# A change to a kernel

A Trainium2 kernel in Tile. Each change is traced through the code before it is run; then its result is given, and at the end why.

## The inputs

From the reference program:

~~~python
kernel_name = 'mk_conv_preact_d2_conv_nhwc128_bc8a62'
~~~

The reference program's inputs, by name, type and shape:

~~~text
x: float32 [1, 256, 256, 128]
L0_conv_kv_x: float32 [1, 256, 256, 128]
L0_conv_bias1: float32 [1, 1, 4, 256, 256]
L0_conv_bias2: float32 [1, 256, 1, 1, 256]
L0_conv_wq: float32 [128, 128]
L0_conv_wk: float32 [128, 128]
L0_conv_wv: float32 [128, 128]
L0_conv_wg: float32 [128, 128]
L0_conv_bg: float32 [128]
L0_conv_wo: float32 [128, 128]
L0_conv_bo: float32 [128]
L1_conv_norm1_w: float32 [1]
L1_conv_norm1_b: float32 [1]
L1_conv_kqv_wr: float32 [3, 1, 8, 16, 8]
L1_conv_kqv_wi: float32 [3, 1, 8, 16, 8]
L1_conv_kqv_bias: float32 [3, 8]
L1_conv_kqv_sw: float32 [3, 8, 1]
L1_conv_kqv_sb: float32 [3, 8]
L1_conv_p_wr: float32 [8, 1, 32, 16]
L1_conv_p_wi: float32 [8, 1, 32, 16]
L1_conv_p_bias: float32 [1]
L1_conv_p_sw: float32 [1, 8]
L1_conv_p_sb: float32 [1]
L1_conv_attn_norm_w: float32 [1]
L1_conv_attn_norm_b: float32 [1]
L1_conv_norm2_w: float32 [4]
L1_conv_norm2_b: float32 [4]
L1_conv_mix_wr: float32 [2, 4, 4, 32, 16]
L1_conv_mix_wi: float32 [2, 4, 4, 32, 16]
L1_conv_mix_bias: float32 [2, 4]
L1_conv_mix_sw: float32 [2, 4, 4]
L1_conv_mix_sb: float32 [2, 4]
L1_conv_mon_w: float32 [4]
L1_conv_mon_b: float32 [4]
~~~

## The kernel

This version passes the check below. Parts that the changes do not touch are left out, as marked.

~~~python
import math
from contextlib import ExitStack
import numpy as np
import concourse.bass as bass
import concourse.tile as tile
from concourse import mybir
from concourse.masks import make_identity
FP = mybir.dt.float32
AF = mybir.ActivationFunctionType
ALU = mybir.AluOpType
AX = mybir.AxisListType
ENG = mybir.EngineType
PSUM = bass.MemoryType.PSUM
DRAM = bass.MemoryType.DRAM
P = 128
# ... lines 16 to 32 left out
def group_stats(nc, pool, psum, mv, gavg, tag):
    mr = pool.tile([P, 2], FP, tag=tag + "_mr", name=tag + "_mr")
    ps = psum.tile([P, 512], FP, tag="a", name=tag + "_ps")
    nc.tensor.matmul(ps[:, 0:1], gavg, mv[:, 0:1], start=True, stop=True)
    nc.scalar.copy(mr[:, 0:1], ps[:, 0:1])
# ... lines 38 to 44 left out
    nc.scalar.copy(gv, ps2[:, 0:1])
# ... lines 46 to 68 left out
        ps = psum.tile([P, 512], FP, tag="a", name=tag + "_ps")
# ... lines 70 to 80 left out
def layer0(tc, I, C, ident, x1d, U, Q2, mv2, groups):
# ... lines 82 to 84 left out
    with ExitStack() as ctx:
# ... lines 86 to 94 left out
        rows = Rows(tc, I, rctx, x1d, U, Q2, mv2, wT, bg, adft, bad, ident)
        steps = rows.run()
        next(steps)
        with tc.tile_pool(name="l0p", bufs=2) as pp, tc.tile_pool(
            name="l0pp", bufs=4, space=PSUM
        ) as ps_p:
# ... lines 101 to 107 left out
            for b in range(NB):
                xb = room[:, 2048 * (1 + b % 5) : 2048 * (2 + b % 5)].rearrange("p (n c) -> p n c", c=P)
                nc.sync.dma_start(xb, xr[b])
                for t in range(4):
                    ps = ps_p.tile([P, 512], FP, tag="a", name=f"xps_{b}_{t}")
                    for k in range(4):
                        nc.tensor.transpose(ps[:, k * P : (k + 1) * P], xb[:, 4 * t + k, :], ident)
                    nc.vector.bn_stats(stats[:, b * 4 + t, :], ps)
                if b == 2:
# ... lines 117 to 119 left out
                    for n in ("wq", "wk", "wv", "wg", "wo"):
# ... lines 121 to 123 left out
                        nc.tensor.transpose(ps[:, 0:P], w, ident)
# ... lines 125 to 127 left out
                        else:
                            nc.scalar.copy(wT[n], ps[:, 0:P])
                    for k, share in ((1, late / NB), (0, 1 - late / NB)):
                        nc.gpsimd.tensor_scalar(gavg[:, k], gavg[:, 0], share, None, ALU.mult)
                if b == 8:
                    rows.prepare(pp, ps_p)
# ... lines 134 to 150 left out
            rows.load(0)
            rows.load(1)
            last = pp.tile([P, 2], FP, name="mv1", bufs=1)
            with tc.manual_schedule(engines={ENG.PE, ENG.Activation, ENG.DVE, ENG.Pool}):
# ... lines 155 to 170 left out
                rows.fold(ps, mr, "wq")
                next(steps)
                rows.fold(ps, mr, "wg")
# ... lines 174 to 176 left out
        with tc.tile_pool(name="l0f", bufs=1) as fp, tc.tile_pool(
            name="l0fp", bufs=1, space=PSUM
        ) as ps_f, tc.tile_pool(name="l0fg", bufs=1, space=PSUM) as ps_g:
# ... lines 180 to 194 left out
            with tc.If(again > 0):
                layer0_general(tc, I, ident, x1d, U, Q2, wT, mr, bg, adft)
# ... lines 197 to 199 left out
def row_sums(nc, U, Q2, mv2, k):
    t = slice(32 * k, 32 * k + 32)
    nc.vector.tensor_reduce(mv2[:, k, 0:1], U[:, 0, t], AX.X, ALU.add)
    nc.vector.tensor_reduce(mv2[:, k, 1:2], Q2[:, t], AX.X, ALU.add)
class Rows:
    def __init__(self, tc, I, ctx, x1d, U, Q2, mv2, wT, bg, adft, bad, ident):
        self.tc, self.I, self.ctx, self.x1d, self.U, self.Q2 = tc, I, ctx, x1d, U, Q2
        self.wT, self.bg, self.adft = wT, bg, adft
        self.bad, self.ident, self.mv2 = bad, ident, mv2
# ... lines 209 to 220 left out
        self.rows, self.raw = {}, {}
# ... lines 222 to 231 left out
    def prepare(self, bp, ps_b):
        nc, I, ident = self.tc.nc, self.I, self.ident
# ... lines 234 to 239 left out
        for h in range(4):
            ps = ps_b.tile([P, 512], FP, tag="a", name=f"b1ps_{h}")
            for c in range(2):
                for j in range(2):
                    nc.tensor.transpose(
                        ps[:, (2 * c + j) * P : (2 * c + j + 1) * P], b1n[:, h, j, c * P : (c + 1) * P], ident
# ... lines 246 to 249 left out
        ps = ps_b.tile([P, 512], FP, tag="a", name="b2ps")
        for c in range(2):
            for j in range(2):
                nc.tensor.transpose(
                    ps[:, (2 * c + j) * P : (2 * c + j + 1) * P], b2n[:, j, c * P : (c + 1) * P], ident
                )
        nc.scalar.copy(self.b2T.rearrange("p c s -> p (c s)"), ps)
    def load(self, g):
        nc = self.tc.nc
        t = self.ld.tile([P, 2, 16, 32], FP, tag="xk", name=f"xk_{g}")
        for k, src in enumerate((self.x, self.kv)):
            pieces = src[2 * g : 2 * g + 2].rearrange("s (b t) c -> t (s b) c", t=32)
            for a in range(4):
                ch = slice(32 * a, 32 * a + 32)
                nc.sync.dma_start(t[ch, k], pieces[:, :, ch])
        self.raw[g] = t
    def run(self):
        tc, NS = self.tc, self.NS
        nc = tc.nc
        ctx, wT, rows, raw = self.ctx, self.wT, self.rows, self.raw
        b1T, b2T, bad = self.b1T, self.b2T, self.bad
        first = ctx.enter_context(tc.tile_pool(name="l0w1", bufs=2))
        ps_a = ctx.enter_context(tc.tile_pool(name="l0a", bufs=4, space=PSUM))
        pairs = {}
        turned = first.tile([P, 6, 512], FP, name="turned", bufs=1)
        def by_columns(out, w, src, start=True, stop=True):
            for h in range(4):
                hd = slice(32 * h, 32 * h + 32)
                nc.tensor.matmul(out[hd], w[:, hd], src, start=start, stop=stop)
        def row(s):
            return pairs[s // 2], slice(256 * (s % 2), 256 * (s % 2) + 256)
# ... lines 281 to 289 left out
        def keys(s):
            p, q = row(s)
            ps = ps_a.tile([P, 512], FP, tag="a", name=f"qk_{s}")
            rows[s] = {"qk": ps}
            by_columns(ps[:, 256:512], wT["wk"], p["kvT"][:, q])
        def project(s):
            p, q = row(s)
            if s not in rows:
                keys(s)
            r = rows[s]
            ps = r.pop("qk")
            by_columns(ps[:, 0:256], self.wn["wq"], p["xT"][:, q])
            r["qkT"] = first.tile([P, 512], FP, tag="qkT", name=f"qkT_{s}")
            nc.scalar.activation(r["qkT"], ps, AF.Identity, bias=self.qb)
        def values(g):
# ... lines 305 to 308 left out
            p["v"] = first.tile([P, 4, P], FP, tag="v", name=f"v_{g}")
            nc.scalar.copy(p["v"].rearrange("p c d -> p (c d)"), ps)
# ... lines 311 to 318 left out
        def scores(s):
            r = rows[s]
            qkT = r["qkT"]
            sc = [ps_s.tile([P, 2, 512], FP, tag=f"s{hp}", name=f"sc_{s}_{hp}") for hp in range(2)]
            for c in range(2):
                for h in range(4):
                    p = slice(32 * h, 32 * h + 32)
# ... lines 326 to 340 left out
        def weigh(s):
            r = rows[s]
            for hp, sc in enumerate(r.pop("sc")):
# ... lines 344 to 355 left out
        def attend(s):
            r = rows.pop(s)
            p, q = row(s)
            ps = ps_a.tile([P, 512], FP, tag="a", name=f"av_{s}")
            for c in range(2):
                for h in range(4):
                    hd = slice(32 * h, 32 * h + 32)
# ... lines 363 to 383 left out
        def store(g):
# ... lines 385 to 387 left out
            for a in range(4):
                ch = slice(32 * a, 32 * a + 32)
                nc.sync.dma_start(pieces[:, :, ch], t[ch])
        def back(g, ps, rows=(0, 1)):
# ... lines 392 to 394 left out
            for s in rows:
                for k in (2 * s, 2 * s + 1):
                    nc.tensor.transpose(ps[:, k * P : (k + 1) * P], p["xT"][:, k * P : (k + 1) * P], self.ident)
                nc.scalar.copy(
# ... lines 399 to 415 left out
        def spectrum(g):
# ... lines 417 to 423 left out
            nc.scalar.copy(
# ... lines 425 to 436 left out
        with tc.manual_schedule(engines={ENG.PE, ENG.Activation, ENG.DVE, ENG.Pool, ENG.SP}):
            values(0)
            turn(1)
            for i in range(0, NS + 1):
# ... lines 441 to 450 left out
                if 0 <= i < NS:
                    exp = rows[i].pop("exp")
# ... lines 453 to 499 left out
def layer0_general(tc, I, ident, x1d, U, Q2, wT, mr, bg, adft):
# ... lines 501 to 503 left out
    with ExitStack() as ctx:
# ... lines 505 to 514 left out
        with tc.For_i(0, NS, 1) as s:
# ... lines 516 to 523 left out
            for j in range(2):
                nc.tensor.transpose(ps[:, j * P : (j + 1) * P], xt[:, j, :], ident)
                nc.tensor.transpose(ps[:, 256 + j * P : 256 + (j + 1) * P], kt[:, j, :], ident)
# ... lines 527 to 549 left out
            for hp in range(2):
# ... lines 551 to 553 left out
                for j in range(2):
                    for hh in range(2):
                        r = slice(32 * (2 * hp + hh), 32 * (2 * hp + hh) + 32)
# ... lines 557 to 571 left out
                for c in range(2):
                    ps = ps_a.tile([P, 512], FP, tag="a", name=f"g_pt{hp}{c}")
                    for k in range(4):
                        nc.tensor.transpose(ps[:, k * P : (k + 1) * P], e[:, k, c * P : (c + 1) * P], ident)
# ... lines 576 to 598 left out
            for j in range(2):
                nc.tensor.transpose(ps[:, j * P : (j + 1) * P], x1[:, j, :], ident)
# ... lines 601 to 605 left out
            nc.scalar.copy(sq, ps[:, 0:256])
# ... lines 607 to 609 left out
def layer1(tc, I, C, ident, x1d, upool, U, Q2, groups, out):
    nc = tc.nc
    NT, H, W = 256, 256, 128
    L = lambda n: I["L1_conv_" + n]
    with ExitStack() as ctx:
        keep = ctx.enter_context(tc.tile_pool(name="keep", bufs=1))
        dram = ctx.enter_context(tc.tile_pool(name="dram", bufs=1, space=DRAM))
        def load_const(pool, name, view=None):
            src = C[name] if view is None else view
            t = pool.tile(list(src.shape), FP, name="k_" + name)
            nc.sync.dma_start(t, src)
# ... lines 621 to 627 left out
        def synth_modes(pool, psum, Z, T, Gd, tag, spare=None, turned=False, chunk=None, ptag="s", gts=None, queues=None,
                        Z0=None):
            both = 512 // T == 4
            for c in range(4) if chunk is None else (chunk,):
                for part in range(1 if both else 2):
# ... lines 633 to 635 left out
                    for ri in range(2) if both else (part,):
                        for jp in range(2):
                            k = 2 * ri + jp if both else jp
                            for i in range(2):
                                for f in range(4):
                                    q = slice(32 * f, 32 * f + 32)
# ... lines 642 to 666 left out
                    for f in range(4):
                        (nc.vector.tensor_copy if f % 2 else nc.scalar.copy)(gt[:, f, :], ps[f])
# ... lines 669 to 680 left out
        head = yctx.enter_context(tc.tile_pool(name="head", bufs=1))
        acol = head.tile([P, 2, 2], FP, name="acol")
# ... lines 683 to 687 left out
        sp = gctx.enter_context(tc.tile_pool(name="sp", bufs=1))
        wp = gctx.enter_context(tc.tile_pool(name="wp", bufs=3))
        psa = gctx.enter_context(tc.tile_pool(name="psa", bufs=3, space=PSUM))
        psg = gctx.enter_context(tc.tile_pool(name="psg", bufs=1, space=PSUM))
        bs1 = load_const(sp, "bsyn")
        at = load_const(sp, "atmean")
# ... lines 694 to 707 left out
        for i, n in enumerate(("kqv_sw", "kqv_sb", "kqv_bias")):
            src = L(n) if i else L(n)[:, :, 0]
            nc.sync.dma_start(hs[:, i, :], src.rearrange("a o -> (a o)").partition_broadcast(P))
# ... lines 711 to 714 left out
        al = sp.tile([P, NT], FP, name="al")
# ... lines 716 to 721 left out
        with tc.manual_schedule(engines=COMPUTE):
# ... lines 723 to 726 left out
            def tokens():
# ... lines 728 to 739 left out
                nc.scalar.copy(mub, ps[:, 0:NT])
# ... lines 741 to 762 left out
                nc.vector.tensor_mul(al, r, n)
                nc.vector.tensor_scalar(al, al, n1[:, 0:1], None, ALU.mult)
                yield
                nc.vector.tensor_mul(be, mub, al)
# ... lines 767 to 769 left out
                for k, src in enumerate((al, be)):
                    for t in range(2):
                        c = (2 * t + k) * P
                        nc.tensor.transpose(ps[:, c : c + P], src[:, t * P : (t + 1) * P], ident)
                nc.scalar.copy(acol.rearrange("p t k -> p (t k)"), ps[:, ::P])
# ... lines 775 to 779 left out
                for i in range(3):
                    nc.vector.tensor_scalar(dg[:, i, :], ident, mrs[:, i : i + 1], None, ALU.mult)
# ... lines 782 to 784 left out
                nc.scalar.copy(rwb, ps[:, P : 2 * P])
                nc.scalar.activation(mrs[:, 0:1], mask, AF.Exp)
                nc.vector.tensor_tensor(bsy, bs1, ps[:, 2 * P : 3 * P], ALU.mult)
                nc.vector.scalar_tensor_tensor(bsy, ps[:, 0:P], at, bsy, ALU.mult, ALU.add)
                yield
            pw, kw, vl = {}, {}, {}
            def weights(k, r):
                def prep512(src, n, sym, dst, name):
                    w = wp.tile([n, 512], FP, tag="w512", name=name + "_w", bufs=2)
                    nc.sync.dma_start(w, src)
# ... lines 795 to 798 left out
                    for c in range(4):
                        nc.tensor.transpose(
                            ps[:, c * n : (c + 1) * n],
                            wt[:, 4 * c : 4 * c + 4, :].rearrange("n g f -> n (g f)"), ident[0:n, 0:n],
# ... lines 803 to 818 left out
                nc.tensor.transpose(ps[:, 0:24], w, ident[0:24, 0:24])
# ... lines 820 to 872 left out
                nc.vector.tensor_add(Wi, Wi, tmp)
                nc.vector.tensor_tensor(tmp, vl["i"], pswb, ALU.mult)
                nc.vector.tensor_add(Wi, Wi, tmp)
                nc.vector.tensor_scalar(nWi, Wi, -1.0, None, ALU.mult)
                yield
            def lows():
                for q in range(0, 8, 2):
                    ps = psa.tile([P, 512], FP, tag="a", name=f"xtps_{q}")
                    for h in range(2):
                        for k in range(2):
                            for j in range(4):
                                f1 = 4 * (q + h) + j
                                f1 -= 32 if f1 >= 16 else 0
                                n = abs(f1)
                                o = ps[32 * j : 32 * j + 32, h * NT : (h + 1) * NT]
                                if f1 == 0:
                                    if k == 0:
                                        nc.tensor.matmul(o, cdft[:, 0, :], Dlo[:, 0, :], start=True, stop=True)
                                else:
                                    kind = (2 if f1 > 0 else 3) if k else 1
                                    nc.tensor.matmul(
                                        o, cdft[:, kind, :], Dlo[:, 2 * n - 1 + k, :], start=(k == 0), stop=(k == 1)
                                    )
                    nc.scalar.copy(XT[:, q : q + 2, :].rearrange("p q t -> p (q t)"), ps)
                    if q == 2:
                        nc.vector.tensor_scalar(xe, XT[0:32, 2, :], wxe, None, ALU.mult)
                    yield
                ps = psa.tile([P, 512], FP, tag="a", name="xlps")
                for r in range(2):
                    for s in range(4):
                        for k in range(2):
                            for i in range(4):
                                f = 4 * i + s
                                f1 = f if f < 8 else f - 16
                                n = abs(f1)
                                o = ps[32 * i : 32 * i + 32, r * NT : (r + 1) * NT]
                                if f1 == 0:
                                    if k == 0:
                                        nc.tensor.matmul(o, cxlo[:, r, 0, s, :], Dlo[:, 0, :], start=True, stop=False)
                                else:
                                    kind = (2 if f1 > 0 else 3) if k else 1
                                    nc.tensor.matmul(
                                        o, cxlo[:, r, kind, s, :], Dlo[:, 2 * n - 1 + k, :],
                                        start=(s == 0 and k == 0), stop=(s == 3 and k == 1),
                                    )
                        if s == 1:
                            yield
                    nc.vector.scalar_tensor_tensor(
                        Xlo[:, r, :], ps[:, r * NT : (r + 1) * NT], wlo[:, 0:1], al, ALU.mult, ALU.mult
                    )
                    yield
                nc.vector.scalar_tensor_tensor(
                    Xlo[0:1, 0, :], be[0:1, :], wlo[0:1, 0:1], Xlo[0:1, 0, :], ALU.mult, ALU.add
                )
                nc.vector.tensor_copy(Xlo[:, 2, :], Xlo[:, 1, :])
                nc.vector.memset(Xlo[0:1, 2, :], 1.0)
                nc.vector.tensor_copy(Xlo[0:1, 1, :], Xlo[0:1, 0, :])
                yield
            ks = [1, 2, 0] + list(range(3, 32))
            gps = [psg.tile([P, NT], FP, name="gps_0"), psg.tile([P, P], FP, name="gps_1")]
            D = {}
            def modes(k):
                ps = psa.tile([P, 512], FP, tag="d", name=f"dps_{k}")
                for hf in range(2):
                    f = 64 * hf + 2 * k
                    last = f == 126
                    nc.tensor.matmul(
                        ps[64 * hf : 64 * hf + 64, :], bdft[:, 0, :], U[:, f : f + 2, :],
                        start=True, stop=not last,
                    )
                    if last:
                        nc.tensor.matmul(ps[64:128, NT:], bdft[:, 1, :], U[:, 128, :], start=False, stop=True)
                D[k] = wp.tile([P, 2, NT], FP, tag="D", name=f"D_{k}")
                d = D[k].rearrange("p a t -> p (a t)")
                if k < 8:
                    nc.vector.tensor_scalar(d, ps, mask, None, ALU.mult)
                else:
                    nc.vector.tensor_copy(d, ps)
                    if k == 8:
                        nc.vector.memset(D[k][0:15, 0, :], 0.0)
# ... lines 953 to 964 stand in the diff
            next(streams[0][1])
            for n, k in enumerate(ks):
                if n + 2 < 32:
                    modes(ks[n + 2])
                for a in range(2):
                    gram(D[k][:, a, :], D[k][:, a, :], n == 0 and a == 0, False)
                for first, stream in streams:
                    if n >= first:
                        next(stream, None)
            for _, stream in streams:
# ... lines 975 to 992 stand in the diff
            wsyn = load_const(late, "wsyn")
            esyn = load_const(late, "esyn")
            bfwd = load_const(late, "bfwd")
            efwd = load_const(late, "efwd")
            om0 = late.tile([P, 2], FP, name="om0")
            mpT = late.tile([P, 2, NT], FP, name="mpT")
            for t in range(2):
                for b in range(2):
                    ps = psa.tile([P, 512], FP, tag="a", name=f"fvps_{t}_{b}")
                    for q in range(4):
                        nc.tensor.transpose(
                            ps[:, q * P : (q + 1) * P], XT[:, 4 * b + q, t * P : (t + 1) * P], ident
                        )
                    nc.scalar.copy(
                        FV[:, t, :, :, 16 * b : 16 * b + 16].rearrange("p r g f -> p (r g) f"),
                        ps.rearrange("p (f x) -> p x f", x=32),
                    )
                nc.vector.tensor_scalar(
                    Tm[:, t].rearrange("p r g f -> p (r g f)"),
                    FV[:, t].rearrange("p r g f -> p (r g f)"), acol[:, t, 0:1], None, ALU.mult,
                )
                nc.vector.tensor_add(Tm[:, t, 0, 0, 0:1], Tm[:, t, 0, 0, 0:1], acol[:, t, 1:2])
            nc.gpsimd.memset(om0[:, 1:2], 2.0)
            nc.gpsimd.tensor_copy(om0[:, 0:1], wsyn[:, 1:2])
        gctx.close()
        NB = 2048
        x1v = x1d.rearrange("(a p) h w -> p a (h w)", p=P)
        xp = yctx.enter_context(tc.tile_pool(name="xp", bufs=2))
        def load_x1(a, u):
            t = xp.tile([P, 2, NB // 2], FP, tag="xt", name=f"xt_{a}_{u}", bufs=3)
            for sc in range(2):
                nc.sync.dma_start(t[:, sc], x1v[:, sc, u * NB // 2 : (u + 1) * NB // 2])
            return t
        xts = {(0, u): load_x1(0, u) for u in range(3)}
        par = _Held(tc.tile_pool(name="spb", bufs=1))
        same4 = load_const(par.pool, "same4")
        sel4 = load_const(par.pool, "sel4")
        ch4 = par.pool.tile([4, 6], FP, name="ch4")
        for i, src in enumerate(
            (L("norm2_w"), L("norm2_b"), L("mix_sb")[0], L("mix_sb")[1], L("mon_w"), L("mon_b"))
        ):
            nc.sync.dma_start(ch4[:, i : i + 1], src.unsqueeze(1))
        an = sp3.tile([P, 2], FP, name="an")
        nc.sync.dma_start(an[:, 0:1], L("attn_norm_w").partition_broadcast(P))
        nc.sync.dma_start(an[:, 1:2], L("attn_norm_b").partition_broadcast(P))
        s4 = par.pool.tile([4, 2, 4], FP, name="s4")
        for l in range(2):
            with nc.allow_non_contiguous_dma(reason="16 elements"):
                nc.sync.dma_start(s4[:, l], L("mix_sw")[l].rearrange("o i -> i o"))
        sp = hctx.enter_context(tc.tile_pool(name="sp2", bufs=1))
        wp = hctx.enter_context(tc.tile_pool(name="wp2", bufs=2))
        psa = hctx.enter_context(tc.tile_pool(name="psa2", bufs=4, space=PSUM))
        psg0 = hctx.enter_context(tc.tile_pool(name="psg0", bufs=4, space=PSUM))
        pT, pr, kf = {}, {}, {}
        mT = sp.tile([P, 2, NT], FP, name="mT")
        Z = sp.tile([P, 4, 2, NT], FP, name="Z")
        def features(o):
            t = wp.tile([P, 2, NT], FP, tag="qt", name=f"qt_{o}")
            kf[o] = wp.tile([P, 2, NT], FP, tag="kf", name=f"kf_{o}")
            nc.scalar.activation(t[:, 0, :], Xlo[:, 1, :], AF.Identity, scale=pim[:, o : o + 1])
            nc.scalar.activation(t[:, 1, :], Xlo[:, 0, :], AF.Identity, scale=npim[:, o : o + 1])
            nc.vector.scalar_tensor_tensor(
                kf[o][:, 0, :], Xlo[:, 0, :], prm[:, o : o + 1], t[:, 0, :], ALU.mult, ALU.add
            )
            nc.vector.scalar_tensor_tensor(
                kf[o][:, 1, :], Xlo[:, 1, :], am[:, o : o + 1], t[:, 1, :], ALU.mult, ALU.add
            )
        def products(o):
            ps = psa.tile([P, 512], FP, tag="a", name=f"sps_{o}")
            for t in range(2):
                for r in range(2):
                    nc.tensor.matmul(
                        ps[:, t * NT : (t + 1) * NT], Xlo[:, 2 * r, t * P : (t + 1) * P], kf[o][:, r, :],
                        start=(r == 0), stop=(r == 1),
                    )
            return ps
        def softmax(o, ps):
            p = pr[o] = wp.tile([P, 2, NT], FP, tag="pr", name=f"pr_{o}", bufs=3)
            st = wp.tile([P, 4], FP, tag="st", name=f"st_{o}")
            p1 = p.rearrange("p t s -> p (t s)")
            nc.vector.scalar_tensor_tensor(
                p1, G.rearrange("p t s -> p (t s)"), hq[:, 0, o : o + 1], ps, ALU.mult, ALU.add
# ... lines 1075 to 1084 left out
        def turn_p(o):
            ps = psa.tile([P, 512], FP, tag="a", name=f"ptps_{o}")
            for sc in range(2):
                for t in range(2):
                    nc.tensor.transpose(
                        ps[:, sc * NT + t * P : sc * NT + (t + 1) * P], pr[o][:, t, sc * P : (sc + 1) * P], ident
                    )
            pT[o] = wp.tile([P, 2, NT], FP, tag="pT", name=f"pT_{o}")
            nc.scalar.copy(pT[o].rearrange("p s t -> p (s t)"), ps)
# ... lines 1094 to 1120 left out
        with tc.manual_schedule(engines=COMPUTE):
# ... lines 1122 to 1145 left out
            for sc in range(2):
                nc.vector.tensor_scalar(mpT[:, sc, :], mT[:, sc, :], acol[:, sc, 0:1], None, ALU.mult)
                d = mpT[:, sc, sc * P : (sc + 1) * P]
                nc.vector.tensor_add(d, d, ident)
# ... lines 1150 to 1153 left out
            for sc in range(2):
                nc.tensor.matmul(
                    ps[0:1, 0:NT], acol[:, sc, 1:2], mT[:, sc, :], start=(sc == 0), stop=(sc == 1)
# ... lines 1157 to 1164 left out
            nc.scalar.copy(m1[0:1, :], ps[0:1, NT:])
# ... lines 1166 to 1197 left out
        def image(ps, gs, bs, rows=range(4)):
            for k, n in enumerate(rows):
                for j in range(4):
                    q = slice(32 * j, 32 * j + 32)
                    nc.tensor.matmul(
                        ps[j][:, k * W : (k + 1) * W], gs[q, n, :], bs[q, :],
                        start=False, stop=(k == len(rows) - 1),
                    )
        def skip(ps, src, blk, stop):
            parts = src if isinstance(src, list) else [src]
            for k, part in enumerate(parts):
                n = slice(k * 4 // len(parts), (k + 1) * 4 // len(parts))
                for j in range(4):
                    for i in range(4):
                        r, o = slice(32 * i, 32 * i + 32), slice(32 * (i ^ j), 32 * (i ^ j) + 32)
# ... lines 1213 to 1216 left out
        def load_modes(gs, Gd, b, tt=None):
            for j in range(4):
                q = slice(32 * j, 32 * j + 32)
# ... lines 1220 to 1239 left out
        sp = sp3
        hstat = sp.tile([P, 64, 6], FP, name="hstat")
        ystat = sp.tile([P, 2, 64, 6], FP, name="ystat")
        with tc.tile_pool(name="psb", bufs=4, space=PSUM) as psa:
# ... lines 1244 to 1269 left out
            def tile(self, name):
                return self.pool.tile([P, 512], FP, tag=self.tag, name=name)
# ... lines 1272 to 1289 left out
        def y_blocks(a, psum, lo, hi, also=None):
            tt = slice(a * P, (a + 1) * P)
# ... lines 1292 to 1330 left out
        class Sums:
            def __init__(self, wp):
                self.wp, self.tiles = wp, []
            def __call__(self, u, xt):
# ... lines 1335 to 1343 left out
                px = slice(u * HB, (u + 1) * HB)
# ... lines 1345 to 1350 left out
        def mix_modes(mk, acc, F, l, tag, cs):
            T, G, n = P, P // 4, len(cs)
            cs = slice(cs[0], cs[0] + n)
# ... lines 1354 to 1358 left out
            def products(k):
                made = mk("m", [P, 4, G, 4], f"{tag}m_{cs.start}_{k}")
                for q in range(of):
# ... lines 1362 to 1364 left out
                    (nc.gpsimd if n < 4 and (k + q) % 3 == 2 else nc.vector).tensor_tensor(
                        made[:, q * n : (q + 1) * n], bc(f, 3, 4), bc(w, 2, G), ALU.mult
# ... lines 1367 to 1369 left out
            for k in range(0, 16, of):
# ... lines 1371 to 1374 left out
                for q in range(of):
                    i, x, r, dst = steps[k + q]
                    nc.tensor.matmul(
                        acc[dst][:, cs.start * T : cs.stop * T], ident, now[:, q * n * T : (q + 1) * n * T],
                        start=(i == 0 and x == 0), stop=(i == 3 and x == 1),
                    )
        def mixed(mk, acc, tag):
            by_c = [z.rearrange("p (c t) -> p c t", c=4) for z in acc]
            Z = mk("f", [P, 4, 2, P], tag + "Z")
            nc.scalar.copy(Z[:, :, 0, :], by_c[0])
# ... lines 1385 to 1391 left out
        def norm(wp, mk, psum, h, sq, tag):
# ... lines 1393 to 1404 left out
            nc.vector.tensor_scalar(dg, ident, left, None, ALU.mult)
# ... lines 1406 to 1411 left out
        def first_modes(a, wp, mk, psum, gts):
            h = halves[a]
            F = mk("F", [P, 4, 2, P], f"F0_{a}")
# ... lines 1415 to 1433 left out
            nc.vector.tensor_scalar(dg[:, 0, :], ident, rho, None, ALU.mult)
            nc.vector.tensor_scalar(dg[:, 1, :], ident, sig, None, ALU.mult)
# ... lines 1436 to 1452 left out
            for c in range(4):
# ... lines 1454 to 1459 left out
                if c == 1:
# ... lines 1461 to 1464 left out
                    nc.tensor.matmul(ps[:, 256:257], ident, ch[:, 2:3], start=False, stop=True)
                    nc.vector.tensor_copy(h.col[:, 13:14], ps[:, 256:257])
                    turned = mk("m", [P, 4, P], f"turned_{a}")
                    for j in range(4):
                        t = turned[:, j].rearrange("k (b d x) -> k b d x", b=2, d=2)
                        nc.vector.tensor_copy(
                            t[:, :: (-1 if j & 2 else 1), :: (-1 if j & 1 else 1)],
                            ident.rearrange("k (b d x) -> k b d x", b=2, d=2),
# ... lines 1473 to 1479 left out
        def first_images(a, wp, yp, psk, pst, first=None):
# ... lines 1481 to 1498 left out
            def add_w(b):
# ... lines 1500 to 1503 left out
                for s in todo:
                    px = slice(s * HB, (s + 1) * HB)
                    nc.scalar.activation(t[:, px], hb[b][:, px], AF.Identity, scale=h.col[:, 3:4])
                for s in todo:
                    px = slice(s * HB, (s + 1) * HB)
                    nc.gpsimd.tensor_tensor(t[:, px], t[:, px], ys.pop((b, s)), ALU.add)
                    nc.gpsimd.dma_start(wd[:, b * NB + s * HB : b * NB + (s + 1) * HB], t[:, px])
            if first is None:
                load(0)
            else:
                ys[0], gss[0] = first
# ... lines 1515 to 1517 left out
            for b in range(17):
# ... lines 1519 to 1533 left out
                if b > 0:
                    turned = by_turn(hb[b - 1])
                    hT = {}
                    for j in (1, 2, 3, 0):
                        ps = pst.tile(f"htps_{a}_{b}_{j}")
                        for n in range(4):
                            nc.tensor.transpose(ps[:, n * P : (n + 1) * P], turned[:, j, n, :], ident)
                        t = hT[j] = wp.tile([P, 512], FP, tag="hT", name=f"hT_{a}_{b}_{j}", bufs=4)
                        if j == 0:
                            (nc.scalar.copy if a else nc.vector.tensor_copy)(t, ps)
# ... lines 1544 to 1555 left out
                if b > 0:
# ... lines 1557 to 1564 left out
                    nc.scalar.copy(yA, psA)
# ... lines 1566 to 1570 left out
        def turned_blocks(h):
            for i in range(4):
                r = slice(32 * i, 32 * i + 32)
# ... lines 1574 to 1594 left out
        def second_modes(a, wp, mk, psum, gts, yts):
            h = halves[a]
            F = mk("F", [P, 4, 2, P], f"F1_{a}")
# ... lines 1598 to 1633 left out
            for k, t in enumerate(mix_modes(mk, acc, F, 1, f"z{a}", range(0, 2))):
# ... lines 1635 to 1667 left out
        class LastModes:
            def __init__(self, op):
                self.op = op
            def load(self):
                tile = lambda tag, bufs, n, name: xp.tile([P, 2, n], FP, tag=tag, name=name, bufs=bufs)
                rows = halves[1].Yd.rearrange("h (r f) t -> h r (f t)", r=2)
                self.low = [tile("xt", 3, 1024, f"YT0_{k}") for k in range(2)]
                for k in range(2):
                    nc.sync.dma_start(self.low[k], rows[0:P, :, 1024 * k : 1024 * k + 1024])
                self.high = [tile("yt", 2, 512, f"YT1_{k}") for k in range(2)] + [tile("xt", 3, 1024, "YT1_2")]
                at = (slice(0, 512), slice(512, 1024), slice(1024, 2048))
                for lo, hi in ((0, 96), (96, P)):
                    for t, c in zip(self.high, at):
                        nc.sync.dma_start(t[lo:hi], rows[P + lo : P + hi, :, c])
# ... lines 1682 to 1687 left out
            def synth(self, c, banks, gt, engines):
                Z = self.Z
                for ri in range(2):
                    for jp in range(2):
                        k = 2 * ri + jp
                        for i in range(2):
                            for f in range(4):
                                q = slice(32 * f, 32 * f + 32)
# ... lines 1696 to 1700 left out
                for f in range(4):
                    (nc.vector.tensor_copy if engines[f] else nc.scalar.copy)(gt[:, f, :], banks[f])
# ... lines 1703 to 1710 left out
            def run(self, psq, o1):
# ... lines 1712 to 1714 left out
                F = op.tile([P, 4, 2, P], FP, tag="ya", name="F1_1", bufs=2)
# ... lines 1716 to 1733 left out
                for k in range(2):
                    nc.scalar.copy(
# ... lines 1736 to 1739 left out
                G = P // 4
                def group(k, n):
                    made = xp.tile([P, 2, 2, G, 4], FP, tag="gs", name=f"z1m_{k}_{n}", bufs=3)
                    pool = n % 3 == 2
                    for q in range(2):
                        i, (x, r, dst) = n // 2, ((0, "r", 0), (1, "n", 0), (0, "i", 1), (1, "r", 1))[2 * (n % 2) + q]
                        src = F[:, 2 * k : 2 * k + 2] if pool else fw[k]
                        f = src[:, :, x, :].rearrange("p c (g i) -> p c g i", i=4)[:, :, :, i]
                        w = mixw[r][:, 2 * k : 2 * k + 2, 16 + 4 * i : 20 + 4 * i]
                        (nc.gpsimd if pool else nc.vector).tensor_tensor(
                            made[:, q], bc(f, 3, 4), bc(w, 2, G), ALU.mult
                        )
                    for q in range(2):
                        nc.tensor.matmul(
                            acc[k][:, n % 2].rearrange("p c t -> p (c t)"), ident,
# ... lines 1755 to 1768 left out
                for r in range(2):
                    nc.scalar.copy(Z[:, 1, r, :], acc[0][:, r, 1])
# ... lines 1771 to 1783 left out
                nc.scalar.copy(Z[:, 2:4, 0, :], acc[1][:, 0])
# ... lines 1785 to 1799 left out
                nc.vector.tensor_scalar(dg, ident, left, None, ALU.mult)
# ... lines 1801 to 1821 left out
        def output(a, b, gs, w, psk):
# ... lines 1823 to 1831 left out
            for s in range(2):
                px = slice(b * NB + s * HB, b * NB + (s + 1) * HB)
# ... lines 1834 to 1854 left out
        class Output1:
            def __init__(self, op):
                self.op, self.ld, self.w, self.blocks = op, {}, {}, {}
            def load(self, k):
                px = slice(k * HB, (k + 1) * HB)
# ... lines 1860 to 1901 left out
        with tc.manual_schedule(engines=COMPUTE | {ENG.SP}):
            with tc.tile_pool(name="psy", bufs=8, space=PSUM) as psy:
# ... lines 1904 to 1909 left out
            with tc.tile_pool(name="mp0", bufs=1) as wp:
# ... lines 1911 to 1914 left out
            with tc.tile_pool(name="hp0", bufs=2) as wp:
                run(first_images(0, wp, xp, bq, br))
            with tc.tile_pool(name="mp1", bufs=1) as wp:
# ... lines 1918 to 1928 left out
                for k, _ in enumerate(iter(lambda: next(m0), None)):
# ... lines 1930 to 1942 left out
            with tc.tile_pool(name="hp1", bufs=2) as hp:
# ... lines 1944 to 1959 left out
            with tc.tile_pool(name="mpq3", bufs=1, space=PSUM) as psq:
                last.run(psq, o1)
            with tc.tile_pool(name="opk1", bufs=8, space=PSUM) as psk:
                o1.run(Banks(psk, "k"))
def constants():
# ... lines 1965 to 1977 left out
    cols = []
    for lo, hi in ((0, 8), (8, 16), (16, 33)):
        cols += [(0, f) for f in range(lo, hi)] + [(1, f) for f in range(max(lo, 1), min(hi, 32))]
    q = 8192.0 ** 0.25
    b = np.zeros((2, W, 64))
    for k, (sin, f) in enumerate(cols):
# ... lines 1984 to 1989 left out
    for k, (sin, f) in enumerate(cols[:31]):
# ... lines 1991 to 2057 left out
def conv_preact_d2(tc, I, C, out):
    nc = tc.nc
    NT, H, W = 256, 256, 128
    with tc.tile_pool(name="top", bufs=1) as top, tc.tile_pool(name="x1p", bufs=1, space=DRAM) as xd:
        ident = top.tile([P, P], FP, name="ident")
        make_identity(nc, ident)
        x1d = xd.tile([NT, H, W], FP, name="x1d")
        held = _Held(tc.tile_pool(name="up", bufs=1, side="right"))
        U = held.pool.tile([P, 129, NT], FP, name="U")
# ... lines 2067 to 2069 left out
        layer0(tc, I, C, ident, x1d, U, Q2, mv2, g2)
        layer1(tc, I, C, ident, x1d, held, U, Q2, g2, out)
# ... lines 2072 to 2079 left out
def kernel(**inputs):
# ... lines 2081 to 2088 left out
    I = {n: dram_in(f"in_{n}_dram", inputs[n]) for n in _INS}
    C = {n: dram_in(f"const_{n}_dram", a) for n, a in constants().items()}
# ... lines 2091 to 2095 left out
~~~

## The check

Each version is built for the chip and then run in the instruction-level simulator with its race detector on. The run must end, and the outputs must be finite and agree with the reference within bounds. A version can fail by a data race, a semaphore race, a deadlock, NaN or inf, wrong values, a read of memory that it has not written, or a refusal by the build. The simulator fills memory that was never written with NaN and refuses most reads of bytes that still belong to an earlier tile. Tile gives a tile its slot at its first write; tiles of one tag take their slots in the order in which the code first writes them, while other ready work may be reordered; a deadlock over slots is found when the kernel is built.

## Change 1, to the kernel above

~~~diff
--- before.py
+++ after.py
@@ -953,12 +953,12 @@
                 if k < 17:
                     nc.scalar.copy(Dlo[:, 2 * k : 2 * k + 2, :].rearrange("p a t -> p (a t)"), ps[0:31, :])
             def gram(lhs, rhs, start, stop):
-                for k in range(2):
-                    for m in (0, 64):
-                        nc.tensor.matmul(
-                            gps[k][m : m + 64], lhs[:, k * P + m : k * P + m + 64], rhs[:, k * P : NT],
-                            start=start, stop=stop,
-                        )
+                for k, at in ((0, 0), (1, 64), (2, 64), (3, 0)):
+                    first = 64 * k
+                    nc.tensor.matmul(
+                        gps[k // 2][at : at + 64, first % P : first % P + NT - first],
+                        lhs[:, first : first + 64], rhs[:, first:], start=start, stop=stop,
+                    )
             streams = [(0, tokens()), (8, weights(0, "r")), (15, weights(1, "i")), (23, both_weights()), (19, lows())]
             modes(ks[0])
             modes(ks[1])
@@ -975,18 +975,36 @@
                 for _ in stream:
                     pass
             gram(xe, xe, False, True)
-            graw = sp.tile([P, P], FP, name="graw")
-            nc.scalar.copy(graw, gps[0][:, P:NT])
+            graw = sp.tile([P, 2, P], FP, name="graw")
+            low64, high64 = slice(0, 64), slice(64, P)
+            upper = sp.tile([64, 64], FP, name="upper")
+            nc.vector.tensor_copy(upper, gps[0][low64, high64])
+            nc.scalar.copy(graw[:, 0], gps[0][:, P:NT])
+            nc.vector.tensor_copy(graw[high64, 1], gps[1][high64, 0:P])
+            nc.vector.tensor_copy(graw[low64, 1, high64], gps[1][low64, high64])
             upool.release_now()
             late = ctx.enter_context(tc.tile_pool(name="late", bufs=1, side="right"))
             hctx = ctx.enter_context(ExitStack())
             low = hctx.enter_context(tc.tile_pool(name="low", bufs=1, side="right"))
             G = low.tile([P, 2, NT], FP, name="G")
-            nc.vector.scalar_tensor_tensor(G[:, 0, :], gps[0], acol[:, 0, 0:1], al, ALU.mult, ALU.mult)
             ps = psa.tile([P, 512], FP, tag="a", name="gtps")
-            nc.tensor.transpose(ps[:, 0:P], graw, ident)
-            nc.vector.scalar_tensor_tensor(G[:, 1, P:NT], gps[1], acol[:, 1, 0:1], al[:, P:NT], ALU.mult, ALU.mult)
-            nc.vector.scalar_tensor_tensor(G[:, 1, 0:P], ps[:, 0:P], acol[:, 1, 0:1], al[:, 0:P], ALU.mult, ALU.mult)
+            nc.tensor.matmul(ps[high64, 0:64], upper, ident[low64, low64], start=True, stop=True)
+            nc.tensor.transpose(ps[:, P:NT], graw[:, 0], ident)
+            nc.tensor.matmul(ps[low64, NT : NT + P], ident[high64, high64], graw[high64, 1], start=True, stop=True)
+            nc.tensor.matmul(
+                ps[high64, NT : NT + 64], graw[high64, 1, high64], ident[high64, high64], start=True, stop=True
+            )
+            nc.tensor.matmul(
+                ps[high64, NT + 64 : NT + P], ident[low64, low64], graw[low64, 1, high64], start=True, stop=True
+            )
+            def tokens_gram(t, src, rows, cols):
+                nc.vector.scalar_tensor_tensor(
+                    G[rows, t, cols], src, acol[rows, t, 0:1], al[rows, cols], ALU.mult, ALU.mult
+                )
+            tokens_gram(0, gps[0][low64], low64, slice(0, NT))
+            tokens_gram(0, gps[0][high64, 64:NT], high64, slice(64, NT))
+            tokens_gram(0, ps[high64, 0:64], high64, low64)
+            tokens_gram(1, ps[:, P : 2 * NT - P], slice(0, P), slice(0, NT))
             FV = low.tile([P, 2, 2, 16, 32], FP, name="FV")
             Tm = low.tile([P, 2, 2, 16, 32], FP, name="Tm")
             bs4 = load_const(late, "bsyn")
~~~

### Trace

1. The diff, hunk by hunk.
- Hunk 1: `gram` now issues four 64-row blocks `(k, at)` into `gps[k // 2]`, with shifted column windows. It touches PSUM tiles `gps_0` [128,256] and `gps_1` [128,128] and the start flags.
- Hunk 2a: `graw` becomes [128,2,128], a new `upper` [64,64] appears in `sp`, and four copies read `gps`.
- Hunk 2b: `gtps` (tag "a", one bank) gets four new matmuls and a moved transpose; `G` is written by four `tokens_gram` calls.

2. `gram` by hand, with NT=256 and P=128. Let S be the symmetric Gram matrix and B0..B3 the 64-token blocks. Every call has lhs = rhs (`D[k][:, a, :]`, then `xe`).
- k=0, at=0, first=0: `gps[0][0:64, 0:256]` = S[B0, 0:256].
- k=1, at=64, first=64: `gps[0][64:128, 64:256]`, rhs columns 64:256, 192 wide on both sides = S[B1, 64:256].
- k=2, at=64, first=128: `gps[1][64:128, 0:128]`, rhs 128:256 = S[B2, B2|B3].
- k=3, at=0, first=192: first % P = 64, `gps[1][0:64, 64:128]`, rhs 192:256 = S[B3, B3].
All widths match and lie inside the tiles. Never written: `gps[0][64:128, 0:64]` and `gps[1][0:64, 0:64]`.

3. Can one `start=True` wipe another group's bits? The Trainium skill, page PSUM — Partial Sum Buffer, states that a first matmul clears the bits of the whole bank on the quadrants it writes. `start` is `n == 0 and a == 0`, so only the first call sets it. In `gps_0`, k=0 covers quadrants 0-1 and k=1 quadrants 2-3; in `gps_1`, k=2 covers 2-3 and k=3 covers 0-1. The two tiles are live together and each is padded to its own bank. Each bank × quadrant holds one group, so the 64 calls (n=0..31, a=0,1) and the closing `gram(xe, xe, False, True)` accumulate intact.

4. Do the copies touch the unwritten corners?
- `upper` ← `gps[0][low64, high64]` = S[B0,B1], from k=0.
- `graw[:, 0]` ← `gps[0][:, 128:256]` = S[0:128, 128:256], from k=0 and k=1.
- `graw[high64, 1]` ← `gps[1][64:128, 0:128]` = S[B2, B2|B3].
- `graw[low64, 1, high64]` ← `gps[1][0:64, 64:128]` = S[B3,B3].
None does. `graw[low64, 1, 0:64]` stays unwritten; later reads are `graw[:, 0]`, `graw[high64, 1]`, `graw[high64, 1, high64]` and `graw[low64, 1, high64]`, all written above. ScalarE and VectorE both read the bank of `gps_0`, accesses within one tile that Tile serialises across engines.

5. Values in `gtps`, with out = lhsT.T @ rhs.
- M1: `ps[64:128, 0:64]` = upper.T = S[B1,B0]. Operands on partitions 0-63.
- T: `ps[:, 128:256]` = S[128:256, 0:128]. Operands on partitions 0-127.
- M3: `ps[0:64, 256:384]` = S[B2, B2|B3]. Operands on 64-127.
- M4: `ps[64:128, 256:320]` = S[B2,B3].T = S[B3,B2]. Operands on 64-127.
- M5: `ps[64:128, 320:384]` = S[B3,B3]. Operands on 0-63.
`ident[high64, high64]` is a 64×64 identity. Both operands of each matmul start on the same partition, and outputs start at 0 or 64. Each `start=True` clears bits only, nothing accumulates in this tile, so the data of earlier writes stays.

6. Coverage of `G`. `G[0:64, 0, :]` comes from `gps[0][low64]`. `G[64:128, 0, 64:256]` comes from k=1's window, and `G[64:128, 0, 0:64]` from M1. For t=1, `2 * NT - P` = 384, so `ps[:, 128:384]` is 256 wide: T, then M3 on the low rows and M4, M5 on the high rows. That is S[128:256, 0:256] in order. Each call has one PSUM tensor input, and `acol[rows]` and `al[rows]` start on the same partition. The arithmetic reproduces the old `G`.

7. Do TensorE neighbours from different row tiles write one bank? The Trainium skill, page TensorE: Matmul & The Clock Gate, states that the row tile follows from the operands' start partition, that matmuls in distinct row groups run concurrently, and that matmuls start and end in program order. That order does not stop them overlapping. All five writes go to the single tile from `psa.tile([P, 512], FP, tag="a", name="gtps")`, 2048 bytes per partition, one bank.
- M1 then T: T spans all rows, which include M1's row group.
- T then M3: again overlapping rows.
- M3 then M4: same row tile 64, outputs in quadrants 0-1 and 2-3. No shared quadrant.
- M4 then M5: both are 64×64 tiles. M4 reads `graw[high64, 1, high64], ident[high64, high64]`, row tile 64. M5 reads `ident[low64, low64], graw[low64, 1, high64]`, row tile 0. Both write `ps[high64, ...]`, quadrants 2-3 of the same bank, 64 columns each.

8. What orders M4 and M5? Their bytes are disjoint (columns 256:320 and 320:384), so no data dependence joins them. Tile gives two TensorE instructions on one bank queue order only, which does not suffice across row tiles. M5 waits on the VectorE copy into `graw[low64, 1, high64]`, which says nothing about M4's completion. That copy can be finished before M4 starts. No printed line puts an instruction or an edge between them. The Trainium skill, page PSUM — Partial Sum Buffer, states that two TensorE writes from different row tiles of one tiling mode into one bank × quadrant collide, with an error from four fp32 columns up. The pair meets each condition: same tiling, different row tiles, same bank and quadrants, 64 columns. M1 (row tile 0, quadrants 2-3) against M4 is the same kind of pair, with only T and M3 between them.

9. Does `gram` have the same hazard? `D[k]` spans 128 partitions, so all four blocks use the full row range. The allocation of `xe` is left out. It is written from `XT[0:32, 2, :]`, and all four blocks slice only its columns, so they share one row tile.

10. Space and slots. `sp` grows by 512 bytes for `graw` and 256 for `upper` per partition, which is small; the total cannot be formed. PSUM allocation is unchanged. `gtps` is read out by VectorE calls that depend only on earlier work, so the `fvps` tiles of tag "a" (bufs=3) get their slots as before.

11. Weighing. Indices, start flags, written regions and values all close in steps 2 to 6. The one open fault is the unordered pair M4, M5 on bank `gtps`, quadrants 2-3, present on every schedule since no wait links them. If the builder refuses such a pair, the failure would come at build time, but no printed line shows that. If the detector does not model row tiles, the values would pass. The forecast is a PSUM bank conflict reported as a data race.

Verdict before the run: it fails with a data race (chance of passing: 30 in 100).

### Result

The version failed with a data race.

~~~text
PsumBankConflict: PSUM bank conflict (core 0): PE WRITE(gtps_23687) and the earlier PE WRITE(gtps_23687) both use PSUM bank 3, partitions 64-95, and nothing orders them: the earlier instruction is PE instruction #13335 and engine PE is only synchronized with PE instructions through #13334. PSUM collision: two Tensor Engine matmuls from different row tiles (stationary operands at SBUF partitions 0 and 64, tiling mode 64x64) write the same PSUM bank quadrant (partitions 64-127 and 64-127) without ordering. The PE array runs different row tiles of one tiling mode concurrently; on trn2 this is NRT error 1004 (PSUM_COLLISION) at 4 or more fp32 columns per matmul and silently wrong sums at 1-2 columns.
Prior Instruction I-23688 :  PE Matmult wait:S[DVE_49]>=1780 out=[dt.float32@gtps_23687_set+32768:[[512, 64], [1, 64]]] in=[dt.float32@ident_60_set:[[128, 64], [1, 64]], dt.float32@upper_23674_set:[[64, 64], [1, 64]]] start_tensor_calc=True stop_tensor_calc=True tile_size=(64, 64) tile_position=(0, 64) 
Current Instruction I-23691 :  PE Matmult out=[dt.float32@gtps_23687_set+33024:[[512, 64], [1, 64]]] in=[dt.float32@ident_60_set+8256:[[128, 64], [1, 64]], dt.float32@graw_23673_set+16576:[[256, 64], [1, 64]]] start_tensor_calc=True stop_tensor_calc=True tile_size=(64, 64) tile_position=(64, 64)  update:S[PE_49]+=4
~~~

## Trying a fix

Step 8 found it, naming the pair M1 and M4: I-23688 is M1 (stationary `upper`, partition 0) and I-23691 is M4 (stationary `graw`, partition 64), both 64x64, writing partitions 64-127 of `gtps`. M5 against M4 is the same slip.

~~~diff
--- before.py
+++ after.py
@@ -978,6 +978,6 @@
             graw = sp.tile([P, 2, P], FP, name="graw")
             low64, high64 = slice(0, 64), slice(64, P)
-            upper = sp.tile([64, 64], FP, name="upper")
-            nc.vector.tensor_copy(upper, gps[0][low64, high64])
+            upper = sp.tile([P, 64], FP, name="upper")
+            nc.vector.tensor_copy(upper, gps[0][:, high64])
             nc.scalar.copy(graw[:, 0], gps[0][:, P:NT])
             nc.vector.tensor_copy(graw[high64, 1], gps[1][high64, 0:P])
@@ -989,12 +989,12 @@
             G = low.tile([P, 2, NT], FP, name="G")
             ps = psa.tile([P, 512], FP, tag="a", name="gtps")
-            nc.tensor.matmul(ps[high64, 0:64], upper, ident[low64, low64], start=True, stop=True)
+            nc.tensor.matmul(ps[high64, 0:64], upper, ident[:, low64], start=True, stop=True)
             nc.tensor.transpose(ps[:, P:NT], graw[:, 0], ident)
             nc.tensor.matmul(ps[low64, NT : NT + P], ident[high64, high64], graw[high64, 1], start=True, stop=True)
             nc.tensor.matmul(
-                ps[high64, NT : NT + 64], graw[high64, 1, high64], ident[high64, high64], start=True, stop=True
+                ps[high64, NT : NT + 64], graw[:, 1, high64], ident[:, high64], start=True, stop=True
             )
             nc.tensor.matmul(
-                ps[high64, NT + 64 : NT + P], ident[low64, low64], graw[low64, 1, high64], start=True, stop=True
+                ps[high64, NT + 64 : NT + P], ident[:, low64], graw[:, 1, high64], start=True, stop=True
             )
             def tokens_gram(t, src, rows, cols):
~~~

M1, M4 and M5 now contract all 128 partitions, as `gram` does, so none has a distinct row tile; M3 alone stays 64x64 and writes quadrants 0-1. The identity columns zero the added rows, which hold finite written Gram values: `gps[0][64:128, 64:128]` and both halves of `graw[:, 1, high64]`. Values, PSUM and bytes per partition stay the same. The remaining risk is the detector's view of M3 beside 128-row matmuls, or a later hidden fault. Chance of passing: 88 in 100.

The patched version passed the check.

The run confirms that the patched version passes with three of the small matmuls at full row range. It was not run on a chip. The patch cures the fault and keeps the block-wise Gram. It gives up the 64-row contraction in M1, M4 and M5, and M4 and M5 now each wait for both copies into `graw[:, 1, high64]`. No run tested the hunks for M1 and M5 separately. The words "as `gram` does" hold for its calls on `D[k]`, which spans 128 partitions; the closing `gram(xe, xe, False, True)` reads `xe`, which is written from the 32 partitions of `XT[0:32, 2, :]` and whose allocation is left out.

## Why change 1 failed

The deciding rule is in the message: TensorE writes from different row tiles of one tiling mode into one bank × quadrant need ordering beyond the queue. Before the change, `gtps` had a single TensorE write, the full-row `nc.tensor.transpose(ps[:, 0:P], graw, ident)`.

On a chip (not run), the adjacent pair M4 and M5 meets the skill's collision condition. Whether the reported pair overlaps across the transpose was not tried.

The trace in hindsight. Right rule and bank, but the deciding pair was misplaced. Steps 7 and 8 decided the forecast, and step 8 also named M1 against M4 as "the same kind of pair", which is the pair reported. Step 11 is false in "The one open fault is the unordered pair M4, M5": there were two such pairs, and M1/M4 is met first. M4/M5 was not reported, and the patched version no longer has it. The result settles both doubts of step 11: the build accepts the pair, and the detector models row tiles. Step 9 rested on the left-out allocation of `xe`. The patched version keeps `gram` and `tokens_gram` unchanged, which supports steps 2, 3 and 6.

To carry over. When a change adds matmuls whose operands cover only part of the partitions and that write one PSUM bank, list the tiling mode, row tile and output quadrants of each. Compare every pair that nothing beyond the queue orders, not only adjacent ones: such a pair conflicts if it has one tiling mode, different row tiles and a shared quadrant.
